# Hand-synchronised GNN layer: ordering between the ScalarE evacuation of the count banks and the TensorE aggregation that reuses them

A Trainium2 kernel in raw Bass, reviewed for correctness before it was run.

## The reference

~~~python
import numpy as np
import jax
import jax.numpy as jnp
def _softmax(x, axis=-1):
    return jax.nn.softmax(x, axis=axis)
def _gelu(x):
    return jax.nn.gelu(x, approximate=True)
def _silu(x):
    return jax.nn.silu(x)
def _sigmoid(x):
    return jax.nn.sigmoid(x)
def _layernorm(x, axis=-1, eps=1e-05):
    m = jnp.mean(x, axis=axis, keepdims=True)
    v = jnp.var(x, axis=axis, keepdims=True)
    return (x - m) / jnp.sqrt(v + eps)
def _scatter_add(tgt, idx, src, axis=0):
    return tgt.at[idx].add(src)
def _segment_sum(src, seg, n):
    return jax.ops.segment_sum(src, seg, n)
kernel_name = 'mk_gnn_preln_d1_gnn_r32_3ea862'
def setup_inputs(seed: int=0):
    np.random.seed(seed)
    _w = jnp.asarray
    def _rec_inputs():
        import jax
        import jax.numpy as jnp
        _gk = jax.random.key(seed)
        x = -0.0002928 + 1 * jax.random.normal(jax.random.fold_in(_gk, 1), (512, 256), jnp.float32)
        _s = jax.random.randint(jax.random.fold_in(_gk, 2), (8192,), 0, 512, jnp.int32)
        _d = jax.random.randint(jax.random.fold_in(_gk, 3), (8192,), 0, 512, jnp.int32)
        _loop = jnp.arange(512, dtype=jnp.int32)
        src = jnp.concatenate([_s, _d, _loop])
        dst = jnp.concatenate([_d, _s, _loop])
        _o = jnp.argsort(dst, stable=True)
        src = src[_o]
        dst = dst[_o]
        return (x, src, dst)
    x, src, dst = _rec_inputs()
    def _L0_gnn_setup():
        import jax, jax.numpy as jnp
        import numpy as np
        N_NODES = 512
        N_EDGES = 8192
        D_IN = 256
        D_OUT = 256
        key = jax.random.key(seed)
        k1, k2, k3, k4 = jax.random.split(key, 4)
        x = jax.random.normal(k1, (N_NODES, D_IN), dtype=jnp.float32)
        edge_index = jax.random.randint(k2, (2, N_EDGES), 0, N_NODES, dtype=jnp.int64)
        limit = float(np.sqrt(6.0 / (D_IN + D_OUT)))
        W = jax.random.uniform(k3, (D_OUT, D_IN), minval=-limit, maxval=limit, dtype=jnp.float32)
        B = jax.random.normal(k4, (D_OUT, D_IN), dtype=jnp.float32) * 0.02
        return {'x': x, 'edge_index': edge_index, 'W': W, 'B': B}
    _L0_gnn_all = _L0_gnn_setup()
    _L0_gnn_in = {k: v for k, v in _L0_gnn_all.items() if k in ('W', 'B')}
    del _L0_gnn_all
    return {'x': x, 'src': src, 'dst': dst, 'L0_gnn_W': _L0_gnn_in['W'], 'L0_gnn_B': _L0_gnn_in['B']}
def reference(x, src, dst, L0_gnn_W, L0_gnn_B):
    import jax
    import jax.numpy as jnp
    def _L0_gnn_ref(x, edge_index, W, B):
        import jax, jax.numpy as jnp
        import numpy as np
        N_NODES = 512
        N_EDGES = 8192
        D_IN = 256
        D_OUT = 256
        N = x.shape[0]
        src = edge_index[0]
        dst = edge_index[1]
        A = jnp.zeros((N, N), dtype=x.dtype).at[dst, src].set(1.0)
        deg = jnp.bincount(dst, length=N).astype(x.dtype)
        inv_deg = 1.0 / jnp.where(deg == 0, 1.0, deg)
        propagated = inv_deg[:, None] * (A @ x)
        return propagated @ W.T + x @ B.T
    edge_index = jnp.stack([src, dst])
    h = jnp.maximum(_layernorm(x, axis=-1), 0.0)
    x = x + _L0_gnn_ref(h, edge_index, L0_gnn_W, L0_gnn_B)
    return x
_drawn_inputs = setup_inputs
def setup_inputs(seed=0):
    import zlib
    import numpy as np
    out = dict(_drawn_inputs(seed))
    spreads = {}
    factors = {}
    for name, (base, spread) in spreads.items():
        noise = np.random.default_rng([zlib.crc32(name.encode()), seed]).standard_normal(out[name].shape)
        drawn = base * np.exp(spread * noise) if base else spread * noise
        out[name] = jnp.asarray(drawn.astype(out[name].dtype))
    for name, factor in factors.items():
        out[name] = (out[name] * factor).astype(out[name].dtype)
    return out
~~~

## The kernel before

This version failed with a data race:

~~~text
PsumBankConflict: PSUM bank conflict (core 0): PE WRITE(bank0) and the earlier Activation READ(bank0) both use PSUM bank 0, partitions 0-31, and nothing orders them: the earlier instruction is Activation instruction #19 and engine PE is only synchronized with Activation instructions through #18. Two engines may not access one 2048-byte PSUM bank within the same 32-partition quadrant at the same time, reads included and whether or not their bytes overlap (here partitions 0-127 on Activation and 0-127 on PE): the bank is one single-ported RAM per partition and the hardware does not arbitrate. On trn2 the NEFF runs to completion and NRT reports TRAINIUM_NC_ERROR_TYPE_PSUM_COLLISION (NRT_EXEC_COMPLETED_WITH_ERR, code 1004), a colliding read can return corrupted data and a colliding Activation or DVE write is mostly dropped; measured for every pairing of a PE write, an Activation read or write and a DVE read or write in one block, clean across quadrants and across banks. Order the two with a semaphore wait, or put them on different banks. (neuron-cc's scheduler fences such pairs, in a pass concourse does not run; Tile serializes the accesses to each PSUM bank.)
Prior Instruction I-207 : ACT Activation out=[dt.float32@cnt_set:[[2048, 128], [1, 512]]] in=[dt.float32@bank0_set:[[512, 128], [1, 512]], 0, 1, 0] func=ActivationFunctionType.Copy  update:S[counts_ready]++1
[cut]
~~~

~~~python
import math
import concourse.bass as bass
import concourse.mybir as mybir
P = 128
N = 512
D = 256
E = 16896
KB = N // P
T = E // P
FC = D // P
COLS = P * KB
EPS = 1e-5
CHUNKS = [3, 6, 9] + [12] * 8 + [9, 6, 3]
STARTS = [sum(CHUNKS[:c]) for c in range(len(CHUNKS) + 1)]
CLEARS = 2
SPREAD = 3.5
def centre(t):
    return (P * t + P / 2) * N / E
def width(c):
    at = [(t + 0.5) / T for t in range(STARTS[c], STARTS[c + 1])]
    stray = max((E - N) ** 0.5 * N / E * (s * (1 - s)) ** 0.5 for s in at)
    return 2 * math.ceil(P * N / E / 2 + 1 + SPREAD * (stray + 0.3))
WIDTHS = [width(c) for c in range(len(CHUNKS))]
RUNS = [(STARTS[c], STARTS[e], w) for c, e, w in (
    (c, next((e for e in range(c, len(WIDTHS)) if WIDTHS[e] != w), len(WIDTHS)), w)
    for c, w in enumerate(WIDTHS) if c == 0 or WIDTHS[c - 1] != w)]
LO_AT = [sum(n * w * KB for n, w in zip(CHUNKS[:c], WIDTHS)) for c in range(len(CHUNKS) + 1)]
def chunk_of(t):
    return max(c for c in range(len(CHUNKS)) if STARTS[c] <= t)
def window(t):
    w = WIDTHS[chunk_of(t)]
    return min(max(round(centre(t) - w / 2), 0), N - w), w
LAST_TILE = [max(t for t in range(T) if window(t)[0] < P * (k + 1)) for k in range(KB)]
def build(nc, edges, x, wb, out):
    fp32, bf16, i32, i16 = mybir.dt.float32, mybir.dt.bfloat16, mybir.dt.int32, mybir.dt.int16
    ALU, ACT, AX = mybir.AluOpType, mybir.ActivationFunctionType, mybir.AxisListType
    sb = lambda name, shape, dt: nc.alloc_sbuf_tensor(name, shape, dt)
    pb = lambda name: nc.alloc_psum_tensor(name, [P, COLS], fp32)
    sem = lambda name: nc.alloc_semaphore(name)
    zeros = sb("zeros", [P, COLS], bf16)
    ones = sb("ones", [P, P], fp32)
    ident = sb("ident", [P, P], fp32)
    iota = sb("iota", [P, P], i16)
    iota_all = sb("iota_all", [P, KB * COLS], i16)
    base_i = sb("base_i", [P, T], i32)
    base = sb("base", [P, T], fp32)
    half = sb("half", [P, KB], fp32)
    ed = sb("ed", [P, 2, T], i32)
    lo = sb("lo", [P, T], i16)
    hi2 = sb("hi2", [P, T, 2], i16)
    rel2 = sb("rel2", [P, T, 2], i16)
    key = sb("key", [P, T], fp32)
    off = sb("off", [P, 2, T], fp32)
    unread = sb("unread", [P, 2, T], bf16)
    n_out = sb("n_out", [P, 1], fp32)
    bad = sb("bad", [1, 1], i32)
    hi_hot = sb("hi_hot", [P, T, P], bf16)
    lo_hot = sb("lo_hot", [P, LO_AT[-1]], bf16)
    lo_full = sb("lo_full", [P, KB * COLS], bf16)
    xs = sb("xs", [P, KB, D], fp32)
    xz = sb("xz", [P, KB, D], fp32)
    wbs = sb("wbs", [P, FC, 2 * D], fp32)
    scratch = sb("scratch", [P, 2 * KB, D], bf16)
    nmean = sb("nmean", [P, KB], fp32)
    vsum = sb("vsum", [P, KB], fp32)
    var = sb("var", [P, KB], fp32)
    rstd = sb("rstd", [P, KB], fp32)
    g = sb("g", [P, KB, D], fp32)
    gT = sb("gT", [P, FC, N], fp32)
    parts = [sb(f"y{i}", [P, KB, D], fp32) for i in range(3)]
    upper = [t[:, :, :].bitcast(bf16).rearrange("p k (d h) -> p k d h", h=2)[:, :, :, 1] for t in parts]
    cnt = sb("cnt", [P, KB, COLS], fp32)
    adj = sb("adj", [P, KB, P, KB], bf16)
    pairs = sb("pairs", [P, KB, P, 2], fp32)
    dsum = sb("dsum", [P, KB, P], fp32)
    degc = sb("degc", [P, KB], fp32)
    inv = sb("inv", [P, KB], fp32)
    res = sb("res", [P, KB, D], fp32)
    bank = [pb(f"bank{k}") for k in range(KB)]
    py = [pb(f"py{j}") for j in range(2)]
    pz = [pb(f"pz{j}") for j in range(2)]
    s_x, s_e, s_w = [sem("x01_loaded"), sem("x23_loaded")], sem("edges_loaded"), sem("weights_loaded")
    s_zero, s_iota, s_ident, s_basei, s_half = (sem(n) for n in (
        "zeros_ready", "iota_ready", "ident_ready", "base_iota", "half_ready"))
    s_prep, s_rel, s_hi, s_lo = (sem(n) for n in ("dve_prep", "rel_ready", "hi_ready", "lo_ready"))
    s_off, s_nout = sem("outside_steps"), sem("n_out_ready")
    s_mean, s_g, s_sq, s_var, s_rstd = (sem(n) for n in (
        "mean_ready", "g_ready", "square_ready", "var_ready", "rstd_ready"))
    s_gt, s_gtc, s_y, s_yc, s_y1, s_y2, s_z, s_xz = (sem(n) for n in (
        "gT_in_psum", "gT_ready", "y_in_psum", "y_ready", "y_first_rest",
        "y_second_rest", "z_in_psum", "xz_ready"))
    s_counts, s_cnt, s_adj, s_dsum, s_prod, s_deg, s_inv, s_res, s_out = (sem(n) for n in (
        "counts_in_psum", "counts_ready", "adj_ready", "degree_sums", "product_in_psum",
        "degrees_clamped", "inv_ready", "result_ready", "out_written"))
    s_pair, s_degp = sem("degree_pairs"), sem("degrees_in_psum")
    s_bp, s_bad, s_full, s_used, s_iall = (sem(n) for n in (
        "bad_in_psum", "bad_ready", "full_window_ready", "full_window_used", "iota_all_ready"))
    xv = x.rearrange("(k p) f -> p k f", p=P)
    ov = out.rearrange("(k p) f -> p k f", p=P)
    wv = wb.rearrange("(c p) f -> p c f", p=P)
    with nc.Block() as block:
        @block.sync
        def _(sp):
            sp.dma_start(ed[:, :, :], edges).then_inc(s_e, 16)
            sp.dma_start(xs[:, 2:KB, :], xv[:, 2:KB, :]).then_inc(s_x[1], 16)
            sp.dma_start(wbs[:, :, :], wv).then_inc(s_w, 16)
            def store(k, rnd):
                sp.wait_ge(s_res, rnd * KB + k + 1)
                sp.dma_start(ov[:, k, :], res[:, k, :]).then_inc(s_out, 16)
            for k in range(KB):
                store(k, 0)
            sp.wait_ge(s_out, 16 * KB)
            sp.wait_ge(s_bad, 1)
            with sp.If(sp.value_load(bad[0:1, 0:1], min_val=0, max_val=E) > 0):
                for k in range(KB):
                    store(k, 1)
                sp.wait_ge(s_out, 32 * KB)
        @block.gpsimd
        def _(pool):
            pool.memset(zeros[:, :], 0.0).then_inc(s_zero, 1)
            pool.iota(base_i[:, :], [[P, T]], base=P // 2, channel_multiplier=0).then_inc(s_basei, 1)
            pool.iota(iota[:, :], [[1, P]], base=0, channel_multiplier=0,
                      allow_small_or_imprecise_dtypes=True).then_inc(s_iota, 1)
            pool.memset(ones[:, :], 1.0).then_inc(s_ident, 1)
            pool.memset(half[:, :], -0.5).then_inc(s_half, 1)
            pool.wait_ge(s_ident, 1)
            pool.affine_select(ident[:, :], ones[:, :], [[-1, P]], ALU.is_equal, 0.0, base=0,
                               channel_multiplier=1).then_inc(s_ident, 1)
            pool.wait_ge(s_rel, 1)
            for a, z, w in RUNS:
                pool.tensor_scalar(off[:, 0, a:z], rel2[:, a:z, 0], w * KB - 1.0, w * KB - 1.0,
                                   ALU.max, ALU.subtract)
            pool.tensor_scalar(off[:, 1, :], rel2[:, :, 0], 0.0, -1.0, ALU.min,
                               ALU.mult).then_inc(s_off, 1)
            pool.wait_ge(s_sq, KB)
            pool.tensor_scalar(var[:, :], vsum[:, :], 1.0 / D, EPS, ALU.mult, ALU.add).then_inc(s_var, 1)
            pool.wait_ge(s_var, 1)
            pool.wait_ge(s_half, 1)
            pool.tensor_tensor(rstd[:, :], var[:, :], half[:, :], ALU.pow).then_inc(s_rstd, 1)
            def split(i, pair):
                ks = slice(2 * pair, 2 * pair + 2)
                pool.tensor_tensor(parts[i + 1][:, ks, :], parts[i][:, ks, :], upper[i][:, ks, :],
                                   ALU.subtract).then_inc((s_y1, s_y2)[i], 1)
            def degree_sum(k, rnd):
                pool.wait_ge(s_cnt, rnd * KB + k + 1)
                if rnd:
                    pool.wait_ge(s_prod, KB)
                c = cnt[:, k, :].rearrange("p (d r) -> p d r", r=KB)
                pool.tensor_tensor(pairs[:, k, :, :], c[:, :, 0:2], c[:, :, 2:4], ALU.add).then_inc(s_pair, 1)
                pool.wait_ge(s_pair, rnd * KB + k + 1)
                pool.tensor_tensor(dsum[:, k, :], pairs[:, k, :, 0], pairs[:, k, :, 1],
                                   ALU.add).then_inc(s_dsum, 1)
            degree_sum(0, 0)
            for pair in range(2):
                pool.wait_ge(s_yc, 2 * pair + 2)
                split(0, pair)
                pool.wait_ge(s_y1, pair + 1)
                split(1, pair)
            for k in range(1, KB):
                degree_sum(k, 0)
            pool.wait_ge(s_bad, 1)
            with pool.If(pool.value_load(bad[0:1, 0:1], min_val=0, max_val=E) > 0):
                pool.iota(iota_all[:, :], [[1, KB * COLS]], base=0, channel_multiplier=0,
                          allow_small_or_imprecise_dtypes=True).then_inc(s_iall, 1)
                for k in range(KB):
                    degree_sum(k, 1)
        @block.scalar
        def _(act):
            act.dma_start(xs[:, 0:2, :], xv[:, 0:2, :]).then_inc(s_x[0], 16)
            for k in range(KB):
                act.wait_ge(s_x[k // 2], 16)
                act.activation(scratch[:, k, :], xs[:, k, :], ACT.Copy, scale=-1.0 / D,
                               accum_out=nmean[:, k:k + 1]).then_inc(s_mean, 1)
            def squares(k):
                act.wait_ge(s_mean, k + 1)
                act.activation(scratch[:, KB + k, :], xs[:, k, :], ACT.Square, bias=nmean[:, k:k + 1],
                               accum_out=vsum[:, k:k + 1]).then_inc(s_sq, 1)
            def gt_out(j):
                act.wait_ge(s_gt, j + 1)
                act.activation(gT[:, j, :], py[j][:, :], ACT.Copy).then_inc(s_gtc, 1)
            def y_out(k):
                act.wait_ge(s_y, k // 2 + 1)
                act.activation(parts[0][:, k, :], py[k // 2][:, k % 2 * D:k % 2 * D + D], ACT.Copy,
                               scale=rstd[:, k:k + 1]).then_inc(s_yc, 1)
            def counts_out(k, rnd):
                if rnd:
                    act.wait_ge(s_used, T + 1)
                    act.wait_ge(s_prod, KB)
                else:
                    act.wait_ge(s_counts, k + 1)
                act.activation(adj[:, k, :, :].rearrange("p d r -> p (d r)"), bank[k][:, :],
                               ACT.Sign).then_inc(s_adj, 1)
                act.activation(cnt[:, k, :], bank[k][:, :], ACT.Copy).then_inc(s_cnt, 1)
            squares(0)
            squares(1)
            gt_out(0)
            squares(2)
            gt_out(1)
            squares(3)
            act.wait_ge(s_off, 1)
            act.activation(unread[:, :, :], off[:, :, :], ACT.Copy, accum_out=n_out[:, :]).then_inc(s_nout, 1)
            act.wait_ge(s_rstd, 1)
            y_out(0)
            y_out(1)
            act.wait_ge(s_bp, 1)
            act.activation(bad[0:1, 0:1], pz[0][0:1, 0:1], ACT.Copy).then_inc(s_bad, 1)
            y_out(2)
            y_out(3)
            for k in range(KB):
                counts_out(k, 0)
            act.wait_ge(s_bad, 1)
            with act.If(act.value_load(bad[0:1, 0:1], min_val=0, max_val=E) > 0):
                for k in range(KB):
                    counts_out(k, 1)
        @block.vector
        def _(dve):
            dve.wait_ge(s_basei, 1)
            for a, z, w in RUNS:
                last = dve.tensor_scalar(base_i[:, a:z], base_i[:, a:z], N / E, -w / 2.0,
                                         ALU.mult, ALU.add)
            last.then_inc(s_prep, 1)
            dve.wait_ge(s_prep, 1)
            dve.tensor_scalar(base[:, :], base_i[:, :], 0.0, float(N - WIDTHS[-1]),
                              ALU.max, ALU.min).then_inc(s_prep, 1)
            dve.wait_ge(s_prep, 2)
            dve.tensor_scalar(base[:, :], base[:, :], float(KB), None, ALU.mult).then_inc(s_prep, 1)
            dve.wait_ge(s_e, 16)
            low = ed[:, :, :].bitcast(i16).rearrange("p a (t h) -> p a t h", h=2)[:, 0, :, 0]
            dve.tensor_scalar(lo[:, :], low, P.bit_length() - 1, None,
                              ALU.logical_shift_right).then_inc(s_prep, 1)
            dve.tensor_scalar(hi2[:, :, :], low[:, :, None].to_broadcast([P, T, 2]), P - 1, None,
                              ALU.bitwise_and).then_inc(s_prep, 1)
            dve.wait_ge(s_prep, 4)
            dve.scalar_tensor_tensor(key[:, :], ed[:, 1, :], float(KB), lo[:, :],
                                     ALU.mult, ALU.add).then_inc(s_prep, 1)
            dve.wait_ge(s_iota, 1)
            def one_hot(c, out, idx, width):
                a, n, h = STARTS[c], CHUNKS[c], width // 2
                o = out.rearrange("p (t h two) -> p t h two", h=h, two=2)
                i0 = iota[:, 0:width].rearrange("p (h two) -> p h two", two=2)[:, None, :, :] \
                    .to_broadcast([P, n, h, 2])
                i1 = idx[:, a:a + n, None, :].to_broadcast([P, n, h, 2])
                return dve.tensor_tensor(o, i0, i1, ALU.is_equal)
            def hi_one_hot(c):
                one_hot(c, hi_hot[:, STARTS[c]:STARTS[c + 1], :].rearrange("p t h -> p (t h)"),
                        hi2, P).then_inc(s_hi, 1)
            def lo_one_hot(c):
                one_hot(c, lo_hot[:, LO_AT[c]:LO_AT[c + 1]], rel2, WIDTHS[c] * KB).then_inc(s_lo, 1)
            def residual(k):
                dve.wait_ge(s_rstd, 1)
                dve.wait_ge(s_z, k // 2 + 1)
                dve.scalar_tensor_tensor(xz[:, k, :], pz[k // 2][:, k % 2 * D:k % 2 * D + D],
                                         rstd[:, k:k + 1], xs[:, k, :], ALU.mult,
                                         ALU.add).then_inc(s_xz, 1)
            def inverse(k, rnd):
                n = rnd * KB + k
                dve.wait_ge(s_degp, n + 1)
                dve.tensor_scalar(degc[:, k:k + 1], py[k % 2][:, k:k + 1], 1.0, None,
                                  ALU.max).then_inc(s_deg, 1)
                dve.wait_ge(s_deg, n + 1)
                dve.reciprocal(inv[:, k:k + 1], degc[:, k:k + 1]).then_inc(s_inv, 1)
            def result(k, rnd):
                n = rnd * KB + k
                dve.wait_ge(s_prod, n + 1)
                dve.wait_ge(s_inv, n + 1)
                dve.wait_ge(s_xz, k + 1)
                if rnd:
                    dve.wait_ge(s_out, 16 * KB)
                dve.scalar_tensor_tensor(res[:, k, :], bank[k][:, 0:D], inv[:, k:k + 1],
                                         xz[:, k, :], ALU.mult, ALU.add).then_inc(s_res, 1)
            dve.wait_ge(s_prep, 5)
            hi_one_hot(0)
            dve.wait_ge(s_prep, 6)
            dve.tensor_tensor(rel2[:, :, :], key[:, :, None].to_broadcast([P, T, 2]),
                              base[:, :, None].to_broadcast([P, T, 2]), ALU.subtract).then_inc(s_rel, 1)
            hi_one_hot(1)
            dve.wait_ge(s_rel, 1)
            lo_one_hot(0)
            lo_one_hot(1)
            for k in range(KB):
                dve.wait_ge(s_mean, k + 1)
                dve.tensor_scalar(g[:, k, :], xs[:, k, :], nmean[:, k:k + 1], 0.0, ALU.add,
                                  ALU.max).then_inc(s_g, 1)
            for c in range(2, len(CHUNKS)):
                hi_one_hot(c)
                lo_one_hot(c)
            for k in range(KB):
                residual(k)
            inverse(0, 0)
            result(0, 0)
            inverse(1, 0)
            result(1, 0)
            inverse(2, 0)
            inverse(3, 0)
            result(2, 0)
            result(3, 0)
            with dve.If(dve.value_load(bad[0:1, 0:1], min_val=0, max_val=E) > 0):
                dve.wait_ge(s_iall, 1)
                with dve.Fori(0, T) as t:
                    dve.wait_ge(s_used, t + 1)
                    dve.tensor_scalar(lo_full[:, :], iota_all[:, :], key[:, bass.ds(t, 1)], None,
                                      ALU.is_equal).then_inc(s_full, 1)
                for k in range(KB):
                    inverse(k, 1)
                    result(k, 1)
        @block.tensor
        def _(pe):
            def clear_counts():
                for k in range(KB):
                    pe.matmul(bank[k][:, :], zeros[:, 0:P], zeros[:, :], start=True, stop=False,
                              skip_group_check=True)
            def tile(t):
                c, (b, w) = chunk_of(t), window(t)
                at = LO_AT[c] + (t - STARTS[c]) * w * KB
                cut = min(w, (b // P + 1) * P - b)
                for d0, d1 in ((0, cut), (cut, w)):
                    if d0 < d1:
                        k, c0 = (b + d0) // P, (b + d0) % P * KB
                        last = pe.matmul(bank[k][:, c0:c0 + (d1 - d0) * KB], hi_hot[:, t, :],
                                         lo_hot[:, at + d0 * KB:at + d1 * KB], start=False,
                                         stop=False, skip_group_check=True)
                if t in LAST_TILE:
                    last.then_inc(s_counts, 1)
            def transposes(j):
                for k in range(KB):
                    if j == 0:
                        pe.wait_ge(s_g, k + 1)
                    m = pe.transpose(py[j][:, k * P:(k + 1) * P], g[:, k, j * P:(j + 1) * P], ident[:, :])
                m.then_inc(s_gt, 1)
            def dense(k, ps, half, done):
                for j in range(FC):
                    m = pe.matmul(ps[k // 2][:, k % 2 * D:k % 2 * D + D], gT[:, j, k * P:(k + 1) * P],
                                  wbs[:, j, half * D:half * D + D], start=(j == 0), stop=(j == FC - 1))
                if k % 2:
                    m.then_inc(done, 1)
            def sum_outside():
                pe.wait_ge(s_nout, 1)
                pe.matmul(pz[0][0:1, 0:1], n_out[:, :], ones[:, 0:1], start=True, stop=True).then_inc(s_bp, 1)
            def degrees(k, rnd):
                n = rnd * KB + k
                pe.wait_ge(s_dsum, n + 1)
                if n >= 2:
                    pe.wait_ge(s_deg, n - 1)
                pe.matmul(py[k % 2][:, k:k + 1], dsum[:, k, :], ones[:, 0:1], start=True,
                          stop=True).then_inc(s_degp, 1)
            def product(k, rnd, parts=range(3)):
                n = rnd * KB + k
                pe.wait_ge(s_adj, n + 1)
                for i in parts:
                    for r in range(KB):
                        if r % 2 == 0:
                            pe.wait_ge((s_yc, s_y1, s_y2)[i], (r + 2, r // 2 + 1)[i > 0])
                        m = pe.matmul(bank[k][:, 0:D], adj[:, k, :, r], upper[i][:, r, :],
                                      start=(i == 0 and r == 0), stop=(i == 2 and r == KB - 1))
                if i == 2:
                    m.then_inc(s_prod, 1)
            def tiles(*chunks):
                for c in chunks:
                    pe.wait_ge(s_hi, c + 1)
                    pe.wait_ge(s_lo, c + 1)
                    for t in range(STARTS[c], STARTS[c + 1]):
                        tile(t)
            pe.wait_ge(s_zero, 1)
            for _ in range(CLEARS):
                clear_counts()
            tiles(0, 1)
            pe.wait_ge(s_ident, 2)
            transposes(0)
            transposes(1)
            tiles(2)
            pe.wait_ge(s_w, 16)
            pe.wait_ge(s_gtc, 2)
            dense(0, py, 0, s_y)
            dense(1, py, 0, s_y)
            tiles(3)
            dense(2, py, 0, s_y)
            dense(3, py, 0, s_y)
            tiles(4)
            sum_outside()
            tiles(5)
            pe.wait_ge(s_bad, 1)
            dense(0, pz, 1, s_z)
            dense(1, pz, 1, s_z)
            tiles(6)
            dense(2, pz, 1, s_z)
            dense(3, pz, 1, s_z)
            tiles(7, 8)
            product(0, 0)
            tiles(9)
            degrees(0, 0)
            product(1, 0)
            tiles(10)
            degrees(1, 0)
            tiles(11, 12, 13)
            product(2, 0)
            degrees(2, 0)
            product(3, 0, range(2))
            degrees(3, 0)
            product(3, 0, range(2, 3))
            pe.wait_ge(s_bad, 1)
            with pe.If(pe.value_load(bad[0:1, 0:1], min_val=0, max_val=E) > 0):
                pe.wait_ge(s_res, KB)
                clear_counts()
                pe.nop().then_inc(s_used, 1)
                with pe.Fori(0, T) as t:
                    pe.wait_ge(s_full, t + 1)
                    for k in range(KB):
                        m = pe.matmul(bank[k][:, :], hi_hot[:, bass.ds(t, 1), :].rearrange("p a b -> p (a b)"),
                                      lo_full[:, k * COLS:(k + 1) * COLS], start=False,
                                      stop=False, skip_group_check=True)
                    m.then_inc(s_used, 1)
                for k in range(KB):
                    product(k, 1)
                    degrees(k, 1)
def kernel(**inputs):
    import numpy as np
    import concourse.bacc as bacc
    from concourse.bass_utils import run_bass_kernel_spmd
    x = np.ascontiguousarray(inputs["x"])
    w, b = np.asarray(inputs["L0_gnn_W"]), np.asarray(inputs["L0_gnn_B"])
    arrays = {
        "edges": np.ascontiguousarray(np.stack(
            [np.asarray(inputs[n]).reshape(T, P).T for n in ("src", "dst")], axis=1)),
        "x": x,
        "wb": np.ascontiguousarray(np.concatenate([w.T, b.T], axis=1)),
    }
    nc = bacc.Bacc("TRN2", target_bir_lowering=False, num_devices=1)
    aps = [nc.dram_tensor(n, a.shape, mybir.dt.from_np(a.dtype), kind="ExternalInput").ap()
           for n, a in arrays.items()]
    out = nc.dram_tensor("out", (N, D), mybir.dt.float32, kind="ExternalOutput").ap()
    build(nc, *aps, out)
    return run_bass_kernel_spmd(nc, [arrays], core_ids=[0]).results[0]["out"]
~~~

## The change

The kernel builds edge counts in four PSUM banks from one-hot matmuls. ScalarE evacuates each bank twice, as a 0/1 adjacency (`adj`) and as raw counts (`cnt`) for the degrees, and TensorE then reuses the same bank for the aggregation product. The revision makes `product` wait on `s_cnt` as well as `s_adj`, so both evacuations of a bank finish before TensorE overwrites it. The rest of the schedule is unchanged: degrees through GpSimd pair sums and a ones-matmul, and a fallback round for edges outside their window.

~~~diff
--- before.py
+++ after.py
@@ -345,8 +345,9 @@
                           stop=True).then_inc(s_degp, 1)
             def product(k, rnd, parts=range(3)):
                 n = rnd * KB + k
                 pe.wait_ge(s_adj, n + 1)
+                pe.wait_ge(s_cnt, n + 1)
                 for i in parts:
                     for r in range(KB):
                         if r % 2 == 0:
                             pe.wait_ge((s_yc, s_y1, s_y2)[i], (r + 2, r // 2 + 1)[i > 0])
~~~

## The check

The check is the build for the chip, then a run in the instruction-level simulator with its race detector on. The run must end, and the outputs must be finite and agree with the reference within bounds. The ways it can end:

A. it passes
B. a data race: two accesses to the same memory (SBUF, PSUM or DRAM) that nothing orders, a PSUM bank conflict among them
C. a semaphore race: a wait that different increments can meet, or an increment or clear that is not ordered with a wait and can change what the wait sees
D. deadlock or hang: instructions wait on each other for ever, whether the build finds the cycle, the simulator stops, or the run times out
E. NaN or inf turns up in an output or on the way
F. wrong values: finite, but they differ from the reference by more than the check allows
G. a read of memory that was never written or still holds another tile's data, or an access out of bounds
H. the build refuses the kernel: no space, an operand or instruction that the hardware rules do not allow, or a check of the builder such as low-precision accumulation
I. the chip stops the program with an error

## The review, before the run

**Count banks `bank[k]`, the reported conflict.** PE writes them in `clear_counts` and `tile`. ACT reads each twice in `counts_out`, `Sign` (`s_adj`) then `Copy` (`s_cnt`). PE overwrites them in `product`, and DVE reads them in `result`. The Trainium skill's PSUM page says two engines may not touch one bank and quadrant at the same time, reads included. `pe.wait_ge(s_cnt, n + 1)` now covers the later of ACT's two reads. ACT issues `counts_out` for k = 0..3 in order, so `s_cnt` = k+1 means bank k's copy is done. All four products pass through this wait.

**Tiles before evacuation.** Widths peak at 22 nodes, so a tile touches at most two banks. `LAST_TILE` works out to 35, 68, 101, 131. `product(0, 0)` follows tile 89, `product(1, 0)` follows tile 101, and products 2 and 3 follow tile 131. No tile writes a bank after its `s_counts` increment.

**Does the new wait deadlock?** `product(0)` needs `s_cnt` 1. ACT reaches `counts_out(0)` after `y_out(3)` and the `bad` copy, which need `s_y` 2, `s_rstd` and `s_bp`. PE supplies `s_y` and `s_bp` by the end of chunk 4, and Pool supplies `s_rstd` without needing any product. Pool's `degree_sum(0, 0)` needs the same `s_cnt` 1 before the splits that raise `s_y1` and `s_y2`. `counts_out(3)` needs tile 131, which precedes `product(2)` on PE. There is no cycle.

**`py` banks.** `gt_out` reads are closed by `s_gtc` 2 before `dense`. `y_out` reads are closed by `s_yc` 4 inside `product(0)`, before `degrees(0)`. `degrees(2)` and `degrees(3)` reuse the banks after `s_deg` 1 and 2, which are DVE's reads in `inverse(0)` and `inverse(1)`. DVE reaches both without needing later PE work.

**`pz` banks.** ACT's read of `pz[0]` into `bad` precedes the dense writes through `pe.wait_ge(s_bad, 1)`. `residual` waits for `s_z`.

**Accumulation bits.** `product` starts only at i = 0, r = 0. `product(3)` is split around `degrees(3)`, but that matmul is in `py[1]`, so its start cannot clear bank 3's bits. Two dense groups share a bank one after the other, and the first is complete when the second starts.

**SBUF.** `parts`, `pairs`, `dsum`, `degc`, `inv`, `xz` and `res` each have a wait on the producer's count, same-engine reads included. DVE loads `bad` with no wait of its own, but it has passed `s_z`, which PE raises after `s_bad`, so the order holds transitively.

**Semaphores.** Each compute semaphore has one incrementing engine. `s_out` is waited on at 64, the full total of four DMAs. Each load semaphore carries one DMA.

**Fallback.** Mid-graph, the window leaves about 8.5 nodes of margin against a spread of 1.94, over four sigma, so `bad` should be 0. If the branch is taken, `product(k, 1)` needs `s_adj` and `s_cnt` of 5+k, which the second `counts_out` provides, and clearing waits for `s_res` 4.

**Numerics and indices.** Three truncated bf16 parts carry the fp32 mantissa of y. `Sign` gives the set semantics, while raw counts give the duplicate-counting degree. Pulling rstd through the relu is valid because it is positive. `base` on chip matches `window(t)` if the integer cast rounds to nearest; the centres are multiples of 1/33, so no value is near a tie. The end clamp only acts in the last chunk.

**Build.** One ordinary wait is added; no new operand or allocation.

**Least trust.** The stretch after `product(0)`, since the earlier run stopped there: the `degrees`/`inverse` ping-pong in `py`, and `product` opening a group in a bank whose count matmuls never set stop. Both close on reading; the second relies on `skip_group_check`.

A 0.87, B 0.04, C 0.01, D 0.02, E 0.01, F 0.03, G 0.005, H 0.01, I 0.005

Forecast: A.

## The result

The version passed the check.

## Why

**The edge that was missing.** In `counts_out`, ACT reads `bank[k]` twice in a row: the `Sign` that raises `s_adj`, then the `Copy` that raises `s_cnt`. The earlier version's `product` waited only for `pe.wait_ge(s_adj, n + 1)`, so its matmul with `start=(i == 0 and r == 0)` could write the bank during the `Copy`. The tool text says exactly this. The prior instruction has `func=ActivationFunctionType.Copy` and writes `cnt_set`, and PE "is only synchronized with Activation instructions through #18" while the read is #19.

**Why the new line closes it.** `pe.wait_ge(s_cnt, n + 1)` stands in `product` before any matmul. ACT works k = 0 to 3 in order, so `s_cnt` at k + 1 means bank k's `Copy` is done. The two versions differ in this line alone; one failed and the other passed. The earlier run stopped at bank 0, but products 1 to 3 had the same gap, and one line inside the shared helper serves all four.

**Why Pool did not already cover it.** `degree_sum(0, 0)` waits for `s_cnt` before Pool makes the splits that raise `s_y1` and `s_y2`. That orders the i = 1 and i = 2 matmuls of `product(0)`. The i = 0 matmuls wait for `s_yc`, which ACT raises before `counts_out(0)`, so they were left open.

**No new deadlock.** In code order the `Copy` follows the `Sign` with no wait between, and `product` already needed that `Sign`. The new wait therefore asks for one more ACT instruction and nothing from PE. The count matmuls come early enough. Tiles 35, 68, 101 and 131 lie in chunks 4, 7, 9 and 13, and `product(0)` to `product(3)` follow chunks 8, 9, 13 and 13.

**`py` reuse.** `degrees(0)` comes after `product(0)`, which waits for `s_yc` 4, the last ACT read of `py`. `degrees(2)` and `degrees(3)` write banks that DVE read in `inverse(0)` and `inverse(1)`, and `pe.wait_ge(s_deg, n - 1)` asks for 1 and 2.

**The split `product(3)`.** Its second call runs `range(2, 3)`, where `start` is false, so it adds to the sum begun earlier. `degrees(3)` between the two calls starts a group in `py[1]`, not in `bank[3]`.

**Small slips that would break it (not run).**
- `wait_ge(s_cnt, n)` would be satisfied at once for k = 0 and leave the same conflict.
- `k + 1` in place of `n + 1` would be right in the first round but already satisfied in the second.
- A wait for `s_cnt` placed only in `degrees` would come after `product` had begun to write.

**Not settled.** Nothing printed shows whether `bad` was above zero, so the fallback round may not have executed. The window estimate says it should not have. The cost of the extra wait in time is not shown either.

## On a chip

The Trainium skill's PSUM page says a bank collision on the chip lets the program run to its end with an error status and possibly corrupted reads, so the new wait matters there too, but no chip run is shown. The code also relies on the cast into `base_i` rounding to nearest so that it matches `window(t)`; nothing shown measures that on the chip. The fallback branch may be untried even in the simulator.

## The review in hindsight

The forecast was right. The step that decided it was naming the `Copy` as "the later of ACT's two reads" and then noting that ACT issues `counts_out` in order, so that one count covers both reads of each bank.

Its deadlock paragraph reached the right answer by walking product 0 and `counts_out(3)`, and left product 1 unwalked. A shorter argument covers all four: the `Copy` directly follows the `Sign` that `product` already waited for, and no wait stands between them.

One place was passed over. In the fallback, `pe.nop().then_inc(s_used, 1)` follows `clear_counts`, and an increment on a nop does not show that earlier matmuls have completed. By reading, it does no harm: the first `s_used` only lets DVE write `lo_full`, which no earlier matmul reads. ACT waits for `T + 1`, whose last increments sit on matmuls. The review's line on semaphores does not show that this was checked.

## What to carry to other kernels

When one engine reads a PSUM bank several times before another engine reuses it, the reuse must wait for the last of those reads, not only for the one whose result it needs. Reads count as conflicts just as writes do. Put the wait in the helper that every reuse goes through, with a count that includes the round. Before adding a wait, check what stands between the instruction already waited for and the new one: a wait there, or on the new instruction, that depends on the waiting engine, directly or through a third engine, can close a cycle.
